# A change to a kernel

A Trainium2 kernel in raw Bass. Each change is traced through the code before it is run; then its result is given, and at the end why.

## The inputs

From the reference program:

~~~python
kernel_name = 'mk_decoder_preln_d1_seqx_r4_9d57a5'
~~~

The reference program's inputs, by name, type and shape:

~~~text
x: float32 [8, 256, 1024]
ctx_4096: float32 [8, 256, 1024]
L0_attn_Win: float32 [128, 1024]
L0_attn_bin: float32 [128]
L0_attn_ln1_w: float32 [4, 128]
L0_attn_ln1_b: float32 [4, 128]
L0_attn_phz_re: float32 [4, 128]
L0_attn_phz_im: float32 [4, 128]
L0_attn_lc_re: float32 [4, 128]
L0_attn_lc_im: float32 [4, 128]
L0_attn_sc_lin: float32 [4, 128]
L0_attn_ln2_w: float32 [4, 128]
L0_attn_ln2_b: float32 [4, 128]
L0_attn_W1: float32 [4, 512, 128]
L0_attn_b1: float32 [4, 512]
L0_attn_W2: float32 [4, 128, 512]
L0_attn_b2: float32 [4, 128]
L0_attn_lnl_w: float32 [128]
L0_attn_lnl_b: float32 [128]
L0_attn_Wout: float32 [1024, 128]
L0_attn_bout: float32 [1024]
L0_xattn_conv_w: float32 [1, 2, 7]
L0_xattn_bn_gamma: float32 [1]
L0_xattn_bn_beta: float32 [1]
L0_ffn_gate_w: float32 [1024, 8]
L0_ffn_expert_w: float32 [8, 1024, 1024]
~~~

## The kernel

This version passes the check below. Parts that the changes do not touch are left out, as marked.

~~~python
from contextlib import ExitStack
import concourse.bass as bass
from concourse import mybir
F32 = mybir.dt.float32
I32 = mybir.dt.int32
U32 = mybir.dt.uint32
BF16 = mybir.dt.bfloat16
ALU = mybir.AluOpType
ACT = mybir.ActivationFunctionType
AX = mybir.AxisListType
ds = bass.ds
P = 128
# ... lines 13 to 19 left out
def decoder_kernel(nc, x, ctx_map, w_in, b_in, ln1_w, ln1_b, phz_re, phz_im, lc_re, lc_im, sc_lin, ln2_w, ln2_b,
                   w1, b1, w2, b2, lnl_w, lnl_b, w_out, b_out, conv_w, bn_gamma, bn_beta, gate_w, expert_w, out):
    B, S, D = x.shape
    DM = w_in.shape[0]
    NL = ln1_w.shape[0]
    FF = w1.shape[1]
    E = gate_w.shape[1]
    N = B * S
    NT = N // P
    KD = D // P
    FT = FF // P
    CW = BANK
    CH = N // CW
# ... lines 33 to 51 left out
    with ctx:
# ... lines 53 to 65 left out
        bank = [ctx.enter_context(nc.psum_tensor(f"bank{i}", [P, BANK], F32)) for i in range(8)]
        ident = sb("ident", [P, P])
        ones = sb("ones", [P, P])
# ... lines 69 to 94 left out
        w1raw = in_t(FF).rearrange("p (t m) -> p t m", t=FT)
# ... lines 96 to 175 left out
        def products(pe, t):
            for n in range(2):
# ... lines 178 to 184 left out
                nc.tensor.matmul(to, ident[:, :], X[:, t, cols], start=False, stop=True).then_inc(o2_mm, 1)
# ... lines 186 to 189 left out
        VISITS = NL * CH
        FINAL = VISITS + CH
# ... lines 192 to 223 left out
        e_stat, e_mean, e_ve, e_rt, e_bc, e_bcs, e_h = (sem(n) for n in ("e_stat", "e_mean", "e_ve", "e_rt", "e_bc", "e_bcs", "e_h"))
# ... lines 225 to 231 left out
        w2c = [in_sel(FT, P) for _ in range(2)]
        cs = [in_sel(P) for _ in range(2)]
        b1f = [in_sel(FT) for _ in range(2)]
# ... lines 235 to 249 left out
        hid = Xf[:, 0:2 * FT * CW].rearrange("p (q t n) -> p q t n", q=2, t=FT)
# ... lines 251 to 253 left out
        BC1, BC2, ZB, OB, HD, SMALL, TURN = 0, 1, 2, 3, (4, 5), 6, 7
# ... lines 255 to 259 left out
        act1, a_turn, b_turn, scanned, a_back, b_back, z_mm, h_mid = (sem(n) for n in ("act1", "a_turn", "b_turn", "scanned", "a_back", "b_back", "z_mm", "h_mid"))
        hid_mm, hid_act, o_mm, h_out = (sem(n) for n in ("hid_mm", "hid_act", "o_mm", "h_out"))
        def chunk(buf, v):
            return buf[:, (v % CH) * CW:(v % CH + 1) * CW]
        def by_seq(buf, v):
            return chunk(buf, v).rearrange("p (b s) -> p b s", b=BPC)
        def par(v, k):
            return layer_par[:, v // CH, k:k + 1]
# ... lines 268 to 281 left out
        def prepared(s):
            p, step = divmod(s + 3, CH)
            return [(0, 0), (0, 1), (0, 2)] if s == -2 else [(p, step)] if 0 < p < NL and step < 3 else []
        with nc.Block() as block:
            @block.sync
            def _(sp):
# ... lines 288 to 320 left out
                sp.dma_start(bout_b, b_out.rearrange("(a d) -> a d", a=1).to_broadcast([P, D])).then_inc(ld_bout, 16)
# ... lines 322 to 328 left out
                sp.dma_start(convw[:, :], conv_w.rearrange("a c j -> a (c j)").to_broadcast([P, 2 * TAPS])).then_inc(ld_misc, 16)
                sp.dma_start(bn_gb[:, 0:1], bn_gamma.rearrange("(a d) -> a d", a=1).to_broadcast([P, 1])).then_inc(ld_misc, 16)
                sp.dma_start(bn_gb[:, 1:2], bn_beta.rearrange("(a d) -> a d", a=1).to_broadcast([P, 1])).then_inc(ld_misc, 16)
# ... lines 332 to 342 left out
                sp.wait_ge(o_mm, VISITS)
# ... lines 344 to 346 left out
            def _(pool):
# ... lines 348 to 355 left out
                def doubled(m):
                    cb = c_m.unsqueeze(2).to_broadcast([P, NL, m])
                    sb_ = s_m.unsqueeze(2).to_broadcast([P, NL, m])
# ... lines 359 to 379 left out
                def power(v, ve_done, done):
                    pool.wait_ge(ve_done, v + 1)
                    g.tensor_tensor(rs[:, v % CH, :], ve[:, v % CH, :], neg_half[:, 0:TPC], ALU.pow).then_inc(done, 1)
                def turn_in(v):
                    hold(pool, act1, v + 1)
                    g.tensor_tensor(by_seq(b_buf, v), by_seq(yn, v), sin_t[:, v // CH:v // CH + 1, :].to_broadcast([P, BPC, S]), ALU.mult).then_inc(b_turn, 1)
                def turn_out(v):
                    hold(pool, scanned, v + 1)
                    g.tensor_tensor(by_seq(b_buf, v), by_seq(b_buf, v), sin_t[:, v // CH:v // CH + 1, :].to_broadcast([P, BPC, S]), ALU.mult).then_inc(b_back, 1)
# ... lines 389 to 433 left out
                g.memset(ident[:, :], 0.0).then_inc(const_ready, 1)
                g.memset(ones[:, :], 1.0).then_inc(const_ready, 1)
# ... lines 436 to 441 left out
                g.affine_select(out=ident[:, :], in_=ident[:, :], compare_op=ALU.not_equal, fill=1.0, base=0,
# ... lines 443 to 448 left out
                g.iota(io_slot, [[1, SLOTS]], base=0, channel_multiplier=0).then_inc(const_ready, 1)
                g.iota(io_rev, [[0, NT], [-1, E]], base=E, channel_multiplier=0).then_inc(const_ready, 1)
                g.iota(io_step, [[0, E], [P, NT]], base=0, channel_multiplier=0).then_inc(const_ready, 1)
                g.iota(io_tok, [[P, NT]], base=1, channel_multiplier=1).then_inc(const_ready, 1)
                g.iota(io_spare, [[0, 1]], base=N + 1, channel_multiplier=1).then_inc(const_ready, 1)
                g.iota(io_part, [[0, 1]], base=0, channel_multiplier=1).then_inc(const_ready, 1)
                g.memset(cos_t[:, :, 0:1], 1.0)
                g.memset(sin_t[:, :, 0:1], 0.0).then_inc(tab_pool, 1)
                pool.wait_ge(set_dve, 17)
                g.tensor_tensor(tmp[:, 8, :], tmp[:, 6, :], pos_half[:, 0:NL], ALU.pow).then_inc(set_pool, 1)
                g.tensor_tensor(tmp[:, 9, :], tmp[:, 6, :], neg_half[:, 0:NL], ALU.pow).then_inc(set_pool, 1)
                for dst, val in ((c_low, LOW), (c_width, HIGH - LOW), (c_one, 1.0), (c_aim, AIM_S), (c_inv, -1.0)):
                    ins = g.memset(dst, val)
                ins.then_inc(sel_pool, 1)
                pool.wait_ge(set_dve, 20)
                for s in range(FIRST, SLOTS_END):
                    if 0 <= s + 4 < CH:
                        power_x(s + 4)
                    if s < -1:
                        for m in range(*((0, 4), (4, 7), (7, 8))[s + 4]):
                            doubled(1 << m)
                    if 0 <= s + 2 < FINAL:
                        power(s + 2, ve1, rt1)
                    if s > 0 and starts(s, 4) is not None:
                        third_threshold(starts(s, 4))
                    if starts(s, 5) is not None:
                        other_end(starts(s, 5))
                        last_threshold(starts(s, 5))
                    if 0 <= s + 1 < VISITS:
                        turn_out(s + 1)
                    if 0 <= s < VISITS:
                        power(s, ve2, rt2)
                    if 0 <= s + 2 < VISITS:
                        turn_in(s + 2)
                    if s == 0:
                        third_threshold(0)
                    if starts(s, 2) is not None:
                        first_thresholds(starts(s, 2))
            @block.tensor
            def _(pe):
                in_turn = [[]]
                def turn_free():
                    for done, n in in_turn[0]:
                        pe.wait_ge(done, n)
                def variance(v, first, done):
                    for i in range(TPC):
                        mm = nc.tensor.matmul(var_at(v, first)[:, i:i + 1], chunk(sq, v)[:, i * P:(i + 1) * P], inv_col[:, :], start=True, stop=True)
                    mm.then_inc(done, 1)
                def spread(v, to, done):
                    for i in range(TPC):
                        mm = nc.tensor.matmul(bank[to][:, i * P:(i + 1) * P], rs[:, v % CH, i:i + 1].to_broadcast([P, P]), ident[:, :], start=True, stop=True)
                    mm.then_inc(done, 1)
                def var_first(v):
                    pe.wait_ge(sq1, v + 1)
                    if v >= 1:
                        pe.wait_ge(ve1, v)
                    if 3 <= v < VISITS + 3:
                        pe.wait_ge(ve2, v - 2)
                    if v >= 1:
                        pe.wait_ge(b1_set, min(max(v - 2, 0) // CH, NL - 1) + 1)
                    variance(v, True, var1)
                def spread_first(v):
                    pe.wait_ge(rt1, v + 1)
                    if v >= 1:
                        pe.wait_ge(yn1, v)
                    else:
                        pe.wait_ge(wo_set, 4)
                    spread(v, BC1, bc1)
                def var_second(v):
                    pe.wait_ge(sq2, v + 1)
                    pe.wait_ge(ve1, v + 3)
                    variance(v, False, var2)
                def spread_second(v):
                    pe.wait_ge(rt2, v + 1)
                    if v >= 1:
                        pe.wait_ge(yn2, v)
                    spread(v, BC2, bc2)
                def z(v):
                    pe.wait_ge(cs_set, v // CH + 1)
                    pe.wait_ge(a_back, v + 1)
# ... lines 529 to 534 stand in the diff
                    pe.wait_ge(w1_s, v // CH + 1)
                    pe.wait_ge(yn2, v + 1)
                    for t in range(FT):
                        if v * FT + t >= 2:
                            pe.wait_ge(hid_act, v * FT + t - 1)
                        nc.tensor.matmul(bank[HD[t % 2]][:, :], w1s[v // CH % 2][:, t * P:(t + 1) * P], chunk(yn, v), start=True, stop=True).then_inc(hid_mm, 1)
                def back(v, first, last):
                    if first == 0:
                        pe.wait_ge(w2_set, v // CH + 1)
                        if v >= 1:
                            pe.wait_ge(h_out, v)
                        pe.wait_ge(h_mid, v + 1)
                        nc.tensor.matmul(bank[OB][:, :], ident[:, :], chunk(H, v), start=True, stop=False)
                    for t in range(first, last):
                        pe.wait_ge(hid_act, v * FT + t + 1)
                        mm = nc.tensor.matmul(bank[OB][:, :], w2c[v // CH % 2][:, t, :], hid[:, v % 2, t, :], start=False, stop=(t == FT - 1))
                    if last == FT:
                        mm.then_inc(o_mm, 1)
                def fill(b, n):
                    if n == 0:
                        for h in range(CT):
                            pe.wait_ge(ctx_in[b % 2][h], (b // 2) * 16 + 16)
                    turn_free()
                    for k in (2 * n, 2 * n + 1):
                        for h in range(CT):
                            mm = nc.tensor.transpose(bank[TURN][:, (k % 2) * S + h * P:(k % 2) * S + (h + 1) * P],
                                                     cin(b, h)[:, k * P:(k + 1) * P], ident[:, :])
                    mm.then_inc(ctx_tp, 1)
                    in_turn[0] = [(ctx_set, 4 * b + n + 1)]
                def prepare(p, step):
                    if step == 0:
                        pe.wait_ge(w1_in, p * 16 + 16)
                        turn_free()
                        for t in range(FT):
                            mm = nc.tensor.transpose(bank[TURN][:, t * P:(t + 1) * P], w1raw[:, t, :], ident[:, :])
                        mm.then_inc(w1_tp, 1)
                        in_turn[0] = [(w1_u, p + 1), (w1_s, p + 1)]
                    if step == 1:
                        pe.wait_ge(w2_in, p * 16 + 16)
                        turn_free()
                        for t in range(FT):
                            mm = nc.tensor.matmul(bank[TURN][:, t * P:(t + 1) * P], w2raw[:, t * P:(t + 1) * P], center[:, :], start=True, stop=True)
                        mm.then_inc(w2_tp, 1)
                        in_turn[0] = [(w2_set, p + 1)]
                    if step == 2:
                        pe.wait_ge(w1_u, p + 1)
                        pe.wait_ge(ve1 if p == 0 else ve2, max(CH * p, 1))
# ... lines 582 to 587 stand in the diff
                        if t >= 1:
                            pe.wait_ge(emb_tpev, 2 * t + h - 1)
                        for j in range(4):
                            k = 4 * h + j
                            mm = nc.tensor.transpose(bank[HD[h]][:, j * P:(j + 1) * P], x_row(t)[:, k * P:(k + 1) * P], ident[:, :])
                        mm.then_inc(emb_tp, 1)
                def embedded(t):
                    q, u = divmod(t, TPC)
                    if u == 0 and q > 0:
                        pe.wait_ge(e_h, q)
                    pe.wait_ge(emb_tpev, 2 * t + 2)
                    for k in range(KD):
                        mm = nc.tensor.matmul(bank[OB][:, u * P:(u + 1) * P], win_t[:, k, :], x_t[t % 2][:, k, :], start=(k == 0), stop=(k == KD - 1))
                    mm.then_inc(emb_mm, 1)
                def embed(q):
                    for u in range(TPC):
                        t = q * TPC + u
                        if t + 1 < NT:
                            x_turned(t + 1)
                        embedded(t)
                    pe.wait_ge(e_rt, q + 1)
                    if q > 0:
                        pe.wait_ge(e_bcs, q)
                    spread(q, ZB, e_bc)
                pe.wait_ge(const_ready, 10)
                pe.wait_ge(ld_rows, 14 * 16)
                nc.tensor.transpose(bank[0][:, 0:59], rows_raw[0:59, :], ident[0:59, 0:59]).then_inc(set_pe, 1)
                pe.wait_ge(set_dve, 4)
                nc.tensor.matmul(bank[1][:, 0:NL], center[:, :], layer_par[:, :, B2], start=True, stop=True)
                nc.tensor.matmul(bank[1][:, NL:NL + 1], center[:, :], block_par[:, 0:1], start=True, stop=True).then_inc(set_pe, 1)
                pe.wait_ge(win_cent, 4)
                for t in range(KD):
                    mm = nc.tensor.matmul(bank[2 + t // 4][:, (t % 4) * P:(t % 4 + 1) * P], nat[:, 0, t * P:(t + 1) * P], center[:, :], start=True, stop=True)
                mm.then_inc(set_pe, 1)
                x_turned(0)
                pe.wait_ge(set_act, 2)
                for s in range(FIRST, SLOTS_END):
                    b0, h0 = batch_at(s, 0)
                    if 0 <= s + 4 < CH:
                        embed(s + 4)
                    if s == -4:
                        pe.wait_ge(ld_wout, 16)
                        pe.wait_ge(set_dve, 30)
                        for t in range(KD):
                            mm = nc.tensor.transpose(bank[t // 4][:, (t % 4) * P:(t % 4 + 1) * P], wo_raw[:, t * P:(t + 1) * P], ident[:, :])
                        mm.then_inc(wo_tp, 1)
                    if s == -3:
                        pe.wait_ge(wo_set, 2)
                        for n in range(2):
                            mm = nc.tensor.matmul(bank[n][:, :], block_par[:, 2:3].to_broadcast([P, P]), wo_t[:, n * BANK:(n + 1) * BANK], start=True, stop=True)
                        mm.then_inc(bo_mm, 1)
                    if 0 <= s - 1 < VISITS:
                        hidden(s - 1)
                    if 0 <= s + 2 < FINAL:
                        spread_first(s + 2)
                    if 0 <= s - 1 < VISITS:
                        back(s - 1, 0, 2)
                    if 0 <= s < VISITS:
                        var_second(s)
                    if 0 <= s - 1 < VISITS:
# ... lines 648 to 667 stand in the diff
                    products(pe, t)
                pe.wait_ge(off_set, 4)
                turn_free()
                nc.tensor.matmul(bank[TURN][:, 0:1], ones[:, :], off_any[:, 0:1], start=True, stop=True).then_inc(off_mm, 1)
            @block.scalar
            def _(act):
                a = nc.scalar
                def square(v, done):
                    a.activation(chunk(sq, v), chunk(H, v), ACT.Square).then_inc(done, 1)
                def last(v):
                    act.wait_ge(o_mm, v + 1)
                    a.activation(chunk(sq, v), bank[OB][:, :], ACT.Square, bias=par(v, B2)).then_inc(sq1, 1)
                    a.activation(chunk(H, v), bank[OB][:, :], ACT.Identity, bias=par(v, B2)).then_inc(h_out, 1)
                def silu(v):
                    act.wait_ge(yn1, v + 1)
                    a.activation(chunk(yn, v), chunk(yn, v), ACT.Silu, scale=par(v, LN1W), bias=par(v, LN1B)).then_inc(act1, 1)
                def hidden(v):
                    act.wait_ge(b1_set, v // CH + 1)
                    for t in range(FT):
                        if v >= 2:
                            act.wait_ge(o_mm, v - 1)
                        act.wait_ge(hid_mm, v * FT + t + 1)
                        a.activation(hid[:, v % 2, t, :], bank[HD[t % 2]][:, :], ACT.Silu, bias=b1f[v // CH % 2][:, t:t + 1]).then_inc(hid_act, 1)
                def copies(b, n):
                    if b >= KEPT:
                        hold(act, masked_out, (b - KEPT) * KD + 2 * n + 2)
                    act.wait_ge(ctx_tp, 4 * b + n + 1)
                    a.activation(tile_y(b, slice(2 * n, 2 * n + 2)), bank[TURN][:, :].rearrange("p (k s) -> p k s", k=2), ACT.Copy,
                                 scale=-1.0).then_inc(ctx_set, 1)
                def count(b, at, sums, done, first, last):
                    for i in range(first, last):
                        out_ = unread[:, i, :] if b == 0 and done is not s2_sum else signs(b, i)
                        a.activation(out_, tile_y(b, i), ACT.Sign, bias=at[b % 2][:, i:i + 1], accum_out=sums[b % 2][:, i:i + 1]).then_inc(done, 1)
                def count_low(b, first, last):
                    hold(act, t0_set, b + 1)
                    count(b, t_lo, s_lo, s0_sum, first, last)
                def count_high(b, first, last):
                    hold(act, s0_sum, b * (2 * KD) + KD + first)
                    count(b, t_hi, s_hi, s0_sum, first, last)
                def count_third(b, first, last):
                    hold(act, t1_set, b + 1)
                    hold(act, s0_sum, b * (2 * KD) + 2 * KD)
                    count(b, t_1, s_1, s1_sum, first, last)
                def count_last(b, first, last):
                    hold(act, t2_set, b + 1)
                    hold(act, s1_sum, b * KD + KD)
                    if b >= 2:
                        hold(act, picked, 4 * (b - 1))
                    count(b, t_2, s_2, s2_sum, first, last)
                def prepare(p, step):
                    if step == 0:
                        act.wait_ge(w1_s, p + 1)
                        if p > 0:
                            hold(act, b1_mm, p)
                        a.copy(w1u, bank[TURN][:, :]).then_inc(w1_u, 1)
                    if step == 1:
                        if p >= 2:
                            hold(act, o_mm, (p - 1) * CH)
                        act.wait_ge(w2_tp, p + 1)
                        a.copy(w2c[p % 2].rearrange("p t m -> p (t m)"), bank[TURN][:, :]).then_inc(w2_set, 1)
                def x_copies(q):
                    for t in range(q * TPC, (q + 1) * TPC):
                        for h in range(2):
                            if t >= 2:
                                act.wait_ge(emb_mm, t - 1)
                            act.wait_ge(emb_tp, 2 * t + h + 1)
                            a.copy(x_t[t % 2][:, 4 * h:4 * h + 4, :], bank[HD[h]][:, :].rearrange("p (k n) -> p k n", k=4)).then_inc(emb_tpev, 1)
                    act.wait_ge(e_bc, q + 1)
                    a.copy(chunk(sq, q), bank[ZB][:, :]).then_inc(e_bcs, 1)
                act.wait_ge(set_pe, 3)
                for n in range(2):
                    a.copy(win_t[:, 4 * n:4 * n + 4, :].rearrange("p k m -> p (k m)"), bank[2 + n][:, :]).then_inc(set_act, 1)
                act.wait_ge(set_dve, 18)
                a.activation(layer_par[:, :, RHO], tmp[:, 10, :], ACT.Tanh).then_inc(set_act, 1)
                for s in range(FIRST, SLOTS_END):
                    b0, h0 = batch_at(s, 0)
                    if 0 <= s + 4 < CH:
                        x_copies(s + 4)
                    if s == -4:
                        act.wait_ge(wo_tp, 1)
# ... lines 748 to 770 left out
                    if 0 <= s - 1 < VISITS:
                        hidden(s - 1)
                    if 0 <= s < VISITS:
# ... lines 774 to 786 left out
                    if 0 <= s + 2 < VISITS:
# ... lines 788 to 794 left out
                    if 0 <= s - 1 < VISITS:
# ... lines 796 to 801 left out
            def _(dve):
                v_ = nc.vector
                def turn_in(v):
                    hold(dve, act1, v + 1)
                    v_.tensor_tensor(by_seq(a_buf, v), by_seq(yn, v), cos_t[:, v // CH:v // CH + 1, :].to_broadcast([P, BPC, S]), ALU.mult).then_inc(a_turn, 1)
                def scan(v):
# ... lines 808 to 811 left out
                    rho = par(v, RHO).to_broadcast([P, S])
# ... lines 813 to 817 left out
                def turn_out(v):
                    hold(dve, scanned, v + 1)
                    v_.tensor_tensor(by_seq(a_buf, v), by_seq(a_buf, v), cos_t[:, v // CH:v // CH + 1, :].to_broadcast([P, BPC, S]), ALU.mult).then_inc(a_back, 1)
                def middle(v):
                    dve.wait_ge(z_mm, v + 1)
                    v_.tensor_tensor(chunk(H, v), chunk(H, v), bank[ZB][:, :], ALU.add).then_inc(h_mid, 1)
                def plus_eps(v, first, var_done, done):
                    dve.wait_ge(var_done, v + 1)
                    v_.tensor_scalar(ve[:, v % CH, :], var_at(v, first), EPS, None, ALU.add).then_inc(done, 1)
                def scale(v, src, bc_done, done):
                    if v >= CH:
                        hold(dve, h_out, v - CH + 1)
# ... lines 830 to 862 left out
                def pick(b):
# ... lines 864 to 869 left out
                    v_.tensor_tensor(chosen, iota_lane[:, 0:WINDOW].unsqueeze(1).to_broadcast([P, KD, WINDOW]),
                                     rank[e].unsqueeze(2).to_broadcast([P, KD, WINDOW]), ALU.is_equal).then_inc(picked, 1)
# ... lines 872 to 901 left out
                def prepare(p, step):
                    if step == 0:
                        if p >= 2:
                            dve.wait_ge(hid_mm, (p - 1) * CH * FT)
                        dve.wait_ge(w1_tp, p + 1)
                        v_.tensor_scalar(w1s[p % 2], bank[TURN][:, :], layer_par[:, p, LN2W:LN2W + 1], None, ALU.mult).then_inc(w1_s, 1)
                        if p >= 2:
                            dve.wait_ge(z_mm, (p - 1) * CH)
                        v_.tensor_scalar(cs[p % 2], center[:, :], layer_par[:, p, SCL:SCL + 1], None, ALU.mult).then_inc(cs_set, 1)
                    if step == 2:
                        if p >= 2:
                            dve.wait_ge(hid_act, (p - 1) * CH * FT)
                        dve.wait_ge(b1_mm, p + 1)
                        v_.tensor_tensor(b1f[p % 2], bank[SMALL][:, 32:32 + FT], layer_par[:, p, B1:B1 + FT], ALU.add).then_inc(b1_set, 1)
# ... lines 916 to 928 left out
                    hold(dve, e_mean, q * TPC + TPC)
                    v_.tensor_scalar(ve[:, q, :], mv[:, :, 1], EPS, None, ALU.add).then_inc(e_ve, 1)
                def embedded(q):
                    dve.wait_ge(emb_mm, q * TPC + TPC)
                    dve.wait_ge(e_bcs, q + 1)
                    v_.tensor_tensor(chunk(H, q), bank[OB][:, :], chunk(sq, q), ALU.mult).then_inc(e_h, 1)
                    hold(dve, e_h, q + 1)
                    v_.tensor_scalar(chunk(H, q), chunk(H, q), block_par[:, 0:1], None, ALU.add).then_inc(emb_ev, 1)
                n_band = [0]
                def banded(ins):
                    n_band[0] += 1
                    ins.then_inc(tab_dve, 1)
                    dve.wait_ge(tab_dve, n_band[0])
                def taps(c):
                    if c == 0:
                        dve.wait_ge(ld_misc, NMISC * 16)
                    banded(v_.tensor_scalar(band[:, c, :], ewide[:, 0:3 * P], convw[:, c * TAPS:c * TAPS + 1], None, ALU.mult))
                    for j in range(1, TAPS):
                        w_ = convw[:, c * TAPS + j:c * TAPS + j + 1]
                        banded(v_.scalar_tensor_tensor(band[:, c, :], ewide[:, j:j + 3 * P], w_, band[:, c, :], ALU.mult, ALU.add))
                dve.wait_ge(const_ready, 17)
                link(v_.tensor_scalar(center[:, :], ident[:, :], -1.0 / P, None, ALU.add))
                dve.wait_ge(set_pe, 1)
                link(v_.tensor_copy(layer_par[:, :, 0:6], bank[0][:, 0:24].rearrange("p (k l) -> p l k", k=6)))
                link(v_.tensor_copy(layer_par[:, :, B1:B1 + FT], bank[0][:, 40:56].rearrange("p (l t) -> p l t", l=NL)))
                link(v_.tensor_copy(block_par[:, 0:3], bank[0][:, 56:59]))
                link(v_.tensor_copy(ph[:, :, :], bank[0][:, 24:40].rearrange("p (k l) -> p k l", k=4)))
                dve.wait_ge(ld_win, 16)
                v_.bn_stats(st6[:, 0, 0:6], nat[:, 0, 0:BANK]).then_inc(win_cent, 1)
                v_.bn_stats(st6[:, 0, 6:12], nat[:, 0, BANK:D]).then_inc(win_cent, 1)
                dve.wait_ge(win_cent, 2)
                v_.bn_aggr(mv[:, 0, :], st6[:, 0, :]).then_inc(win_cent, 1)
                dve.wait_ge(win_cent, 3)
                v_.tensor_scalar(nat[:, 0, :], nat[:, 0, :], mv[:, 0, 0:1], None, ALU.subtract).then_inc(win_cent, 1)
                re, im, lr, li = (ph[:, k, :] for k in range(4))
                t_re, t_im, t_max, t_inv, t_a, t_b, t_q, t_z, t_sq, t_rsq, t_r, c_m, s_m, t_c, t_s = (tmp[:, k, :] for k in range(15))
                link(v_.scalar_tensor_tensor(t_re, re, -1.0, re, ALU.mult, ALU.max))
                link(v_.scalar_tensor_tensor(t_im, im, -1.0, im, ALU.mult, ALU.max))
                link(v_.tensor_tensor(t_max, t_re, t_im, ALU.max))
                link(v_.tensor_scalar(t_inv, t_max, 1e-37, None, ALU.max))
                link(v_.reciprocal(t_inv, t_inv))
                link(v_.tensor_tensor(t_a, re, t_inv, ALU.mult))
                link(v_.tensor_tensor(t_b, im, t_inv, ALU.mult))
                link(v_.tensor_scalar(t_z, t_max, 0.0, None, ALU.is_equal))
                link(v_.tensor_tensor(t_a, t_a, t_z, ALU.add))
                link(v_.tensor_tensor(t_c, t_a, t_a, ALU.mult))
                link(v_.tensor_tensor(t_s, t_b, t_b, ALU.mult))
                link(v_.tensor_tensor(t_q, t_c, t_s, ALU.add))
                dve.wait_ge(set_pool, 2)
                link(v_.tensor_tensor(t_r, t_max, t_sq, ALU.mult))
                assert n_link[0] == 18
                link(v_.tensor_tensor(c_m, t_a, t_rsq, ALU.mult))
                link(v_.tensor_tensor(s_m, t_b, t_rsq, ALU.mult))
                x_stats(0)
                link(v_.tensor_tensor(t_re, lr, t_a, ALU.mult))
                link(v_.tensor_tensor(t_im, li, t_b, ALU.mult))
                link(v_.tensor_tensor(t_re, t_re, t_im, ALU.subtract))
                link(v_.tensor_tensor(layer_par[:, :, UR0], t_re, t_rsq, ALU.mult))
                link(v_.tensor_tensor(t_re, lr, t_b, ALU.mult))
                link(v_.tensor_tensor(t_im, li, t_a, ALU.mult))
                link(v_.tensor_tensor(t_re, t_re, t_im, ALU.add))
                link(v_.scalar_tensor_tensor(layer_par[:, :, UI0], t_re, -1.0, t_rsq, ALU.mult, ALU.mult))
                dve.wait_ge(set_pe, 2)
                link(v_.tensor_copy(layer_par[:, :, B2], bank[1][:, 0:NL]))
                link(v_.tensor_copy(block_par[:, 0:1], bank[1][:, NL:NL + 1]))
                assert n_link[0] == 30
                link(v_.tensor_copy(iota_lane[:, :], io_lane))
                link(v_.tensor_copy(iota_slot[:, :], io_slot))
                link(v_.tensor_copy(rev_e[:, :, :], io_rev))
                link(v_.tensor_copy(step_t[:, :, :], io_step))
                link(v_.tensor_copy(tok1[:, :], io_tok))
                link(v_.tensor_copy(spare[:, :], io_spare))
                link(v_.tensor_scalar(io_part, io_part, 5, None, ALU.logical_shift_right))
                link(v_.tensor_copy(quarter[:, :], io_part))
                link(v_.tensor_scalar(later_t[:, :], step_t[:, :, :].rearrange("p e t -> p (e t)"), 0.0, None, ALU.is_gt))
                for s in range(FIRST, SLOTS_END):
                    b1, h1 = batch_at(s, 1)
                    b7, h7 = batch_at(s, 7)
                    b9, h9 = batch_at(s, 9)
                    if 0 <= s + 2 < FINAL:
# ... lines 1009 to 1016 stand in the diff
                        if p > 0 and step == 0:
# ... lines 1018 to 1023 stand in the diff
                            means(b1)
                    if 0 <= s + 1 < VISITS:
                        scan(s + 1)
                    if 0 <= s < VISITS:
                        plus_eps(s, False, var2, ve2)
                    if b7 is not None:
                        greatest(b7, h7, 0)
                    if 0 <= s + 2 < FINAL:
                        scale(s + 2, BC1, bc1, yn1)
                    if 0 <= s + 1 < VISITS:
                        turn_out(s + 1)
                    if b9 is not None:
                        mask(b9, h9)
                    if b7 is not None:
                        taken(b7, h7)
                    if b7 is not None:
                        greatest(b7, h7, 1)
                        if h7 == 1:
                            pick(b7)
                    if 0 <= s + 4 < CH:
                        embedded(s + 4)
                    if s == -4:
                        dve.wait_ge(wo_ev, 2)
                        for n in range(2):
                            v_.tensor_scalar(wout_t[:, n * BANK:(n + 1) * BANK], bank[n][:, :], block_par[:, 1:2], None, ALU.mult).then_inc(wo_set, 1)
                    if s == -3:
                        dve.wait_ge(bo_mm, 1)
                        dve.wait_ge(ld_bout, 16)
                        for n in range(2):
                            v_.tensor_tensor(bout_b[:, n * BANK:(n + 1) * BANK], bank[n][:, :], bout_b[:, n * BANK:(n + 1) * BANK], ALU.add).then_inc(wo_set, 1)
                    for p, step in prepared(s):
                        if p == 0 or step == 2:
                            prepare(p, step)
                    if 0 <= s < VISITS:
                        scale(s, BC2, bc2, yn2)
                    if s in (0, 1):
                        taps(s)
                    if s == 2:
                        split_bias()
                hold(dve, masked_out, B * KD)
                v_.tensor_scalar(off, m_cnt, -float(KC), None, ALU.add).then_inc(off_set, 1)
                hold(dve, off_set, 1)
                v_.tensor_tensor(off, off, off, ALU.mult).then_inc(off_set, 1)
                hold(dve, off_set, 2)
                v_.tensor_reduce(off_one, off, AX.X, ALU.max).then_inc(off_set, 1)
                hold(dve, off_set, 3)
                v_.tensor_scalar(off_any, off_one, 0.25, None, ALU.is_gt).then_inc(off_set, 1)
                hold(dve, off_mm, 1)
                v_.tensor_copy(off_i[:, :], bank[TURN][:, 0:1]).then_inc(off_set, 1)
        free = TPC * D
        cin_all = Xf[:, free:free + CT * D].rearrange("p (h l) -> p h l", h=CT)
        WA = S + PADS
        w_all = Xf[:, free + CT * D:free + CT * D + KD * WA].rearrange("p (i s) -> p i s", i=KD)
        assert free + CT * D + KD * WA <= 3 * free
        top_all = Xf[:, 3 * free:3 * free + KD * 8].rearrange("p (i s) -> p i s", i=KD)
        all_in, all_tp, all_w, all_max, all_rep, all_mask = (sem(n) for n in ("all_in", "all_tp", "all_w", "all_max", "all_rep", "all_mask"))
        with nc.Block() as block:
            @block.sync
            def _(sp):
                missed = sp.value_load(off_i[0:1, 0:1], min_val=0, max_val=P)
                with sp.If(missed > 0):
                    sp.sem_inc(all_tp, 1)
                    with sp.Fori(0, B) as b:
                        sp.wait_ge(all_tp, b + 1)
                        sp.dma_start(cin_all, ctx_map[ds(b, 1), :, :].rearrange("a (h p) l -> p (a h) l", p=P)).then_inc(all_in, 16)
            @block.tensor
            def _(pe):
                missed = pe.value_load(off_i[0:1, 0:1], min_val=0, max_val=P)
                with pe.If(missed > 0):
                    with pe.Fori(0, B) as b:
                        pe.wait_ge(all_in, b * 16 + 16)
                        pe.wait_ge(all_w, b * 5 + 1)
                        for k in range(KD):
                            for h in range(CT):
                                mm = nc.tensor.transpose(bank[k // 2][:, (k % 2) * S + h * P:(k % 2) * S + (h + 1) * P],
                                                         cin_all[:, h, k * P:(k + 1) * P], ident[:, :])
                        mm.then_inc(all_tp, 1)
            @block.vector
            def _(dve):
                v = nc.vector
# ... lines 1104 to 1245 left out
        def weighted(k, j):
            return nc.vector.tensor_tensor(of_prob[k][:, :, j, 0:SLOTS], at_slot[k][:, :, 0:SLOTS], piece[j][:, k, :].unsqueeze(2).to_broadcast([P, NT, SLOTS]), ALU.mult)
# ... lines 1248 to 1275 left out
        with nc.Block() as block:
# ... lines 1277 to 1311 left out
            def _(pe):
                def turned(t):
                    b, u = divmod(t, CT)
                    pe.wait_ge(ln_out, t + 1)
                    for j in range(KU):
                        if b > 0 and u == 0:
                            pe.wait_ge(t_set, (b - 1) * KD + 2 * j + 2)
                        for k in (2 * j, 2 * j + 1):
                            at = (k % 2) * S + u * P
                            mm = nc.tensor.transpose(bank[TB[j]][:, at:at + P], ring[u][:, k * P:(k + 1) * P], ident[:, :])
# ... lines 1322 to 1345 left out
                nc.tensor.matmul(bank[1][:, 0:2], ones[:, :], gsum[:, :], start=True, stop=True).then_inc(g_pe, 1)
                pe.wait_ge(g_dve, 6)
                nc.tensor.matmul(bank[6][:, 0:2], ones[:, :], gsum[:, :], start=True, stop=True).then_inc(g_pe, 1)
                first_part(pe, 2, KU, KD)
                first_part(pe, 3, 0, KU)
                def back(b):
                    for n in range(2):
                        wait_gated(pe, b, n)
                        for h in range(CT):
                            if b > 0:
                                pe.wait_ge(x2_done, 4 * (b - 1) + 2 * n + h + 1)
                            for j in range(KU):
                                mm = nc.tensor.transpose(bank[BACK[2 * h + n]][:, j * P:(j + 1) * P], T[:, n * KU + j, b * S + h * P:b * S + (h + 1) * P], ident[:, :])
                            mm.then_inc(back_mm, 1)
                def first_turned(c):
                    pe.wait_ge(p1_cp, c + 1)
                    for u in range(GROUP // P):
                        t = c * (GROUP // P) + u
                        mm = nc.tensor.transpose(bank[P1_BANK][:, t * E:(t + 1) * E], by_expert[c % 2][:, u * P:(u + 1) * P], ident[0:E, 0:E])
# ... lines 1365 to 1377 left out
                nc.tensor.matmul(bank[P1_BANK][:, NT * E:NT * E + E], ones[:, :], g_part, start=True, stop=True).then_inc(gs_mm, 1)
# ... lines 1379 to 1391 left out
                nc.tensor.matmul(bank[TOTAL][:, 0:E], ones[:, :], prefix[:, :, NT - 1], start=True, stop=True).then_inc(r_pe, 1)
                nc.tensor.matmul(bank[PLACE][:, 0:NT * E], upto_neg[:, :], flat(either), start=True, stop=False)
                nc.tensor.matmul(bank[PLACE][:, 0:NT * E], ones[:, :], flat(prefix), start=False, stop=True).then_inc(r_pe, 1)
# ... lines 1395 to 1407 left out
            def _(act):
# ... lines 1409 to 1462 left out
                for k in range(QK):
                    a.copy(sel[:, k, :].rearrange("p (i b) -> p i b", i=QK), ident[:, k * QP:(k + 1) * QP].unsqueeze(1).to_broadcast([P, QK, QP])).then_inc(r_sel, 1)
                a.copy(lane_row, iota_lane[:, :]).then_inc(r_sel, 1)
                a.activation(tile_base, step_t[:, 0, :].unsqueeze(2).to_broadcast([P, NT, WIDE]), ACT.Copy, scale=float(QK)).then_inc(r_sel, 1)
# ... lines 1467 to 1471 left out
            def _(dve):
# ... lines 1473 to 1524 left out
                link(v.tensor_tensor(z[:, :, :], z[:, :, :], gmean[:, :].unsqueeze(2).to_broadcast([P, 2, KD * B]), ALU.subtract))
# ... lines 1526 to 1530 left out
                link(v.tensor_tensor(z[:, :, :], z[:, :, :], grs[:, :].unsqueeze(2).to_broadcast([P, 2, KD * B]), ALU.mult))
# ... lines 1532 to 1542 left out
                def over_e(ap):
                    return ap.unsqueeze(2).to_broadcast([P, NT, E])
                def over_t(ap):
                    return ap.unsqueeze(1).to_broadcast([P, NT, E])
# ... lines 1547 to 1616 left out
                route(v.tensor_tensor(full[:, :, :], step_t[:, :, :], bank[TOTAL][:, 0:E].unsqueeze(2).to_broadcast([P, E, NT]), ALU.is_lt))
                route(v.tensor_reduce(need[:, :], full[:, :, :], AX.X, ALU.add))
                route(v.tensor_tensor_scan(end, ones[:, 0:E], need[:, :], 0.0, ALU.mult, ALU.add))
                dve.wait_ge(r_pe, 2)
                route(v.scalar_tensor_tensor(place[:, :, :], begin.unsqueeze(1).to_broadcast([P, NT, E]), float(P),
                                             bank[PLACE][:, 0:NT * E].rearrange("p (e t) -> p t e", e=E), ALU.mult, ALU.add))
                route(v.tensor_tensor(hot[:, :, :, :], hot[:, :, :, :], place[:, :, :].unsqueeze(1).to_broadcast([P, 2, NT, E]), ALU.mult))
# ... lines 1624 to 1629 left out
                for k in range(2):
                    route(v.tensor_tensor(at_slot[k][:, :, 0:SLOTS], iota_slot[:, :].unsqueeze(1).to_broadcast([P, NT, SLOTS]),
                                          slot_i[:, k, :].unsqueeze(2).to_broadcast([P, NT, SLOTS]), ALU.is_equal))
# ... lines 1633 to 1668 left out
        with nc.Block() as block:
# ... lines 1670 to 1763 left out
            def _(dve):
# ... lines 1765 to 1786 left out
                weigh(dve, v.tensor_tensor(past[:, :, :], iota_slot[:, :].unsqueeze(1).to_broadcast([P, E, SLOTS]),
                                      end.unsqueeze(2).to_broadcast([P, E, SLOTS]), ALU.is_ge))
# ... lines 1789 to 1859 left out
~~~

## The check

Each version is built for the chip and then run in the instruction-level simulator with its race detector on. The run must end, and the outputs must be finite and agree with the reference within bounds. A version can fail by a data race, a semaphore race, a deadlock, NaN or inf, wrong values, a read of memory that it has not written, or a refusal by the build. The simulator fills memory that was never written with NaN and refuses most reads of bytes that still belong to an earlier tile.

## Change 1, to the kernel above

~~~diff
--- before.py
+++ after.py
@@ -529,6 +529,8 @@
                     pe.wait_ge(b_back, v + 1)
                     if v >= 1:
                         pe.wait_ge(h_mid, v)
+                    else:
+                        pe.wait_ge(e_bcs, CH)
                     nc.tensor.matmul(bank[ZB][:, :], cs[v // CH % 2], chunk(a_buf, v), start=True, stop=False)
                     nc.tensor.matmul(bank[ZB][:, :], cs[v // CH % 2], chunk(b_buf, v), start=False, stop=True).then_inc(z_mm, 1)
                 def hidden(v):
@@ -582,6 +584,12 @@
                         for t in range(FT):
                             mm = nc.tensor.matmul(bank[SMALL][:, 32 + t:33 + t], w1u[:, t * P:(t + 1) * P], layer_par[:, p, LN2B:LN2B + 1], start=True, stop=True)
                         mm.then_inc(b1_mm, 1)
+                dense = ones[:, :].bitcast(BF16).unsqueeze(1).to_broadcast([P, 2, 2 * P])
+                def keep_busy(s, n):
+                    if 0 <= s - 1 < VISITS:
+                        pe.wait_ge(hid_act, s * FT)
+                        for i in range(n):
+                            nc.tensor.matmul(bank[HD[0]][:, :].rearrange("p (a n) -> p a n", a=2), ident[:, :].bitcast(BF16)[:, 0:P], dense, start=(i == 0), stop=(i == n - 1))
                 def x_turned(t):
                     pe.wait_ge(x_in[t % RING], (t // RING) * 16 + 16)
                     for h in range(2):
@@ -648,20 +656,23 @@
                         back(s - 1, 2, FT)
                     if b0 is not None:
                         fill(b0, 2 * h0)
+                    keep_busy(s, 2)
                     for p, step in prepared(s):
                         if p > 0 and step == 2:
                             prepare(p, step)
                     if 0 <= s < VISITS:
                         spread_second(s)
+                    if 0 <= s + 1 < VISITS:
+                        z(s + 1)
+                    keep_busy(s, 3)
                     if b0 is not None:
                         fill(b0, 2 * h0 + 1)
                     for p, step in prepared(s):
                         if p == 0 or step < 2:
                             prepare(p, step)
+                    keep_busy(s, 2)
                     if 0 <= s + 3 < FINAL:
                         var_first(s + 3)
-                    if 0 <= s + 1 < VISITS:
-                        z(s + 1)
                 pe.wait_ge(yn1, FINAL)
                 pe.wait_ge(b_split, 12)
                 for t in range(EARLY):
@@ -1009,8 +1020,6 @@
                         plus_eps(s + 2, True, var1, ve1)
                     if 0 <= s + 5 < CH:
                         x_stats(s + 5)
-                    if 0 <= s < VISITS:
-                        middle(s)
                     if 0 <= s + 1 < VISITS:
                         turn_in(s + 1)
                     for p, step in prepared(s - 1):
@@ -1018,6 +1027,8 @@
                             prepare(p, step)
                     if b7 is not None:
                         without_under(b7, h7)
+                    if 0 <= s < VISITS:
+                        middle(s)
                     if b1 is not None:
                         stats(b1, h1)
                         if h1 == 1:
~~~

### Trace

1. Hunks in order.
 - `z`: new `else` wait, `e_bcs` ≥ CH when v = 0, before writing `bank[ZB]` (bank 2).
 - `keep_busy(s, n)`: waits `hid_act`, then n bf16 matmuls from `ident` and `ones` into `bank[HD[0]]` (bank 4), no increment.
 - PE slot loop: three `keep_busy` calls (2, 3, 2); `z(s + 1)` moves from the slot's end to after `spread_second(s)`.
 - DVE slot loop: `middle(s)` leaves its place before `turn_in(s + 1)` and lands after `prepare` and `without_under`.

2. Sizes. `bank[0][:, 0:24]` with k=6 gives NL = 4; FT·P fills one 512-column TURN bank, so FT = 4. The line holding `BANK` is left out, but `bank[OB]` carries a chunk of CW = 512. Embedding spreads into bank 2 at slots -4 to CH-5 while `z(0)` comes at slot -1, and 40:56 holds l·t = 16. CH = 4 fits: embedding then ends at slot -1, and VISITS = 16.

3. Operands of `keep_busy`. `ones` [128,128] fp32 becomes [128,256] bf16, broadcast to [128,2,256]: 512 moving columns. The stationary is 128 bf16 columns. Output is [128,2,256] fp32, exactly 2 KiB, one bank. The Trainium skill's PSUM page limits a matmul output to one bank, and this meets it. Halves of 1.0 are 0 and 1.0 in bf16, so all values are finite. PE has waited `const_ready` 10 long before slot 1, and earlier fp32 transposes already use `ident`.

4. Does a dummy overwrite a hidden value that ACT still has to read? At s=1, `pe.wait_ge(hid_act, s * FT)` asks 4: visit 0's four activations, including t=0 and t=2 from bank 4. At s=8 it asks 32; at s=16 it asks 64, which is VISITS·FT, the total. `back(s - 1, 2, FT)` has already waited for that same count, so no new cycle arises. The reads are complete.

5. Does a dummy land on the next hidden value? `hidden(s)` is later on PE, with `start=True`, and the PSUM and TensorE pages of the Trainium skill say matmuls complete in program order and `first_mm` clears the bank's bits. ACT reads bank 4 only after `hid_mm` of that later matmul, so the dummies are ordered before it. `x_turned` uses bank 4 too, but ends by slot -1, before the first dummy.

6. `z(0)` at slot -1: `embed(3)` on PE spreads into bank 2 earlier in the slot; ACT `x_copies(3)` copies it out and raises `e_bcs` to 4. The new wait asks CH = 4, after `e_bc` 4 is issued. It guards the bank and can be met.
 For v ≥ 1, `h_mid` ≥ v means `middle(v - 1)` has read the bank. `cs_set` 1 comes from DVE slot -2; `cs_set` 2 comes at DVE slot 2, and `z(4)` needs it at slot 3.

7. Can the early z block PE against its own later work? `z(s + 1)` needs `a_back` and `b_back` s+2 and `h_mid` s+1. DVE slot s before `turn_out(s + 1)` needs `var1` s+3 (PE slot s-1), `z_mm` s+1 (slot s-1), `var2` s+1 and `bc1` s+3 (both issued earlier in slot s). `scale(s + 2)` holds `h_out` s-1, from visit s-2. At slot 8: var1 11, z_mm 9, var2 9, bc1 11, h_out 7. None needs the displaced `fill(b0, 2 * h0 + 1)`, `prepare` or `var_first` of the same slot. Pool's `turn_out` precedes its `power(s, ve2, rt2)`. The bodies of `batch_at`, `stats` and some ACT lines are left out; the stage-1 argument indicates work filled a slot earlier.

8. `middle` later: does `var_second(s)` starve? It waits `sq2`, which needs `middle(s)`. Ahead of that now stand `turn_in(s + 1)` (act1 s+2, the printed silu range placing it in slot s-1), `prepare(p, 0)` and `without_under`. For p=1 the latter prepare runs at DVE slot 2 and waits `w1_tp` 2, PE slot 1; for p=2 it adds hid_mm 16 and z_mm 4, both old. `without_under` is left out; its stage index 7 follows the stage-5 threshold, so a same-slot dependence is not shown.

9. Data under the moved `middle`: it writes H chunk s and reads bank 2; `turn_in` touches `a_buf` chunk s+1 and `yn`. At s=3, chunk 0 of `a_buf` is rewritten, last read by `z(0)`, whose `z_mm` DVE met in `middle(0)`. No lost ordering.

10. Forecast: no fault is established. The riskiest new access is the dummy write to bank 4, closed by `pe.wait_ge(hid_act, s * FT)`; the residual risk is the unseen waits around step 8. A pass is expected.

Verdict before the run: it passes the check (chance of passing: 85 in 100).

### Result

The version passed the check.

## Why change 1 passed

A near version failed with a data race:

~~~text
PsumBankConflict: PSUM bank conflict (core 0): PE WRITE(bank2) and the earlier Activation READ(bank2) both use PSUM bank 2, partitions 0-31, and nothing orders them: the earlier instruction is Activation instruction #53 and engine PE is only synchronized with Activation instructions through #52.
Prior Instruction I-2951 : ACT TensorCopy wait:S[e_bc]>=4 out=[dt.float32@nat_set+3584:[[4096, 128], [1, 512]]] in=[dt.float32@bank2_set:[[512, 128], [1, 512]]]  update:S[e_bcs]++1
[cut]
~~~

From that version to this one:

~~~diff
--- before.py
+++ after.py
@@ -530,4 +530,6 @@
                     if v >= 1:
                         pe.wait_ge(h_mid, v)
+                    else:
+                        pe.wait_ge(e_bcs, CH)
                     nc.tensor.matmul(bank[ZB][:, :], cs[v // CH % 2], chunk(a_buf, v), start=True, stop=False)
                     nc.tensor.matmul(bank[ZB][:, :], cs[v // CH % 2], chunk(b_buf, v), start=False, stop=True).then_inc(z_mm, 1)
~~~

Bank 2 (`ZB`) is where the change could most easily have broken. At slot -1, `embed(3)` ends with `spread(q, ZB, e_bc)`. ACT's `a.copy(chunk(sq, q), bank[ZB][:, :])` reads that bank and raises `e_bcs` to 4. In the same slot, `z(s + 1)` is `z(0)` and writes the bank again.

For v ≥ 1, `pe.wait_ge(h_mid, v)` orders the write behind the bank's reader. For v = 0 the added `pe.wait_ge(e_bcs, CH)` does so, with CH = 4, which the message's `S[e_bc]>=4` fits.

The near version differs only by lacking that `else`. Its message names a PE write of bank 2 against ACT instruction #53, the copy updating `e_bcs`, with PE synchronized only through #52. The rule, from the message, is that accesses to one bank by two engines must be ordered; the Trainium skill's PSUM page states the same per bank and quadrant, and says the hardware does not arbitrate.

In the kernel before the change the pair was not guarded by name. There `z(0)` stood after `var_first(2)`, whose `pe.wait_ge(sq1, v + 1)` asks 3. That square, whose call is in left-out lines, comes a slot before the copy on ACT, so this wait did not order the pair; `z(0)` also stood after `fill(b0, 2 * h0 + 1)`, whose `turn_free()` waits for a `ctx_set` that ACT raises after the copy.

The dummy matmuls into bank 4 rest on `pe.wait_ge(hid_act, s * FT)`.

The trace in hindsight. Step 6 decided it: it placed `embed(3)`, the copy raising `e_bcs` to 4 and `z(0)` in slot -1, and closed the bank with the new wait. Step 4 closed the dummy writes: 4, 32 and 64 recount correctly. Step 8 speaks of a printed `silu` range where only the line `if 0 <= s + 2 < VISITS:` is printed and its body is left out. Steps 7 and 8 leaned on left-out lines: `batch_at`, `stats`, the ACT calls of `silu` and the squares, and `without_under`. The pass settles, for the simulator, the doubt whether `middle` after `without_under` stalls `var_second`.

To carry over. When a PSUM write is moved earlier on its engine's queue, check for its first trip which wait covers the bank's last reader on another engine, since a wait that stood between may have ordered the pair only by accident.
